# Ordering of the Pool engine's half-partition context remainder against the softmax normalisation before it in the attention pipeline

A Trainium2 kernel in raw Bass, reviewed for correctness before it was run.

## The reference

~~~python
import numpy as np
import jax
import jax.numpy as jnp
def _softmax(x, axis=-1):
    return jax.nn.softmax(x, axis=axis)
def _gelu(x):
    return jax.nn.gelu(x, approximate=True)
def _silu(x):
    return jax.nn.silu(x)
def _sigmoid(x):
    return jax.nn.sigmoid(x)
def _layernorm(x, axis=-1, eps=1e-05):
    m = jnp.mean(x, axis=axis, keepdims=True)
    v = jnp.var(x, axis=axis, keepdims=True)
    return (x - m) / jnp.sqrt(v + eps)
def _scatter_add(tgt, idx, src, axis=0):
    return tgt.at[idx].add(src)
def _segment_sum(src, seg, n):
    return jax.ops.segment_sum(src, seg, n)
kernel_name = 'mk_xattn_seq_d1_seqx_r4_1e631f'
def setup_inputs(seed: int=0):
    np.random.seed(seed)
    _w = jnp.asarray
    def _rec_inputs():
        import jax
        import jax.numpy as jnp
        _rk = jax.random.key(seed)
        x = 7.22e-05 + 1 * jax.random.normal(jax.random.fold_in(_rk, 1), (32, 256, 256), jnp.float32)
        _lenS = 256 - jax.random.randint(jax.random.fold_in(_rk, 7), (32,), 0, max(1, 256 // 4) + 1, jnp.int32)
        _lenS2 = 256 - jax.random.randint(jax.random.fold_in(_rk, 8), (32,), 0, max(1, 256 // 4) + 1, jnp.int32)
        _ctx_768P = jax.random.normal(jax.random.fold_in(_rk, 11), (32, 16, 192), jnp.float32)
        _ctx_768c = jax.random.dirichlet(jax.random.fold_in(_rk, 511), 0.3 * jnp.ones((16,), jnp.float32), (32, 256))
        _ctx_768t = jnp.einsum('bsk,bkd->bsd', _ctx_768c, _ctx_768P)
        _ctx_768t = _ctx_768t * jax.lax.rsqrt(jnp.mean(jnp.square(_ctx_768t)) + 1e-12) * 0.953939
        ctx_768 = -0.00055796 + 0.999787 * (_ctx_768t + 0.3 * jax.random.normal(jax.random.fold_in(_rk, 611), (32, 256, 192), jnp.float32))
        return (x, ctx_768)
    x, ctx_768 = _rec_inputs()
    def _L0_xattn_setup():
        import jax, jax.numpy as jnp
        import numpy as np
        D_MODEL = 256
        D_COND = 192
        N_HEADS = 16
        D_HEAD = 64
        D_ATTN = N_HEADS * D_HEAD
        D_FF = 4 * D_MODEL
        def _layernorm(x, g, b, eps=1e-05):
            mu = jnp.mean(x, axis=-1, keepdims=True)
            var = jnp.var(x, axis=-1, keepdims=True)
            return (x - mu) * jax.lax.rsqrt(var + eps) * g + b
        def _attention(xq, xkv, wq, wk, wv, wo, bo):
            B, S, _ = xq.shape
            T = xkv.shape[1]
            q = (xq @ wq).reshape(B, S, N_HEADS, D_HEAD)
            k = (xkv @ wk).reshape(B, T, N_HEADS, D_HEAD)
            v = (xkv @ wv).reshape(B, T, N_HEADS, D_HEAD)
            scale = D_HEAD ** (-0.5)
            attn = jnp.einsum('bihd,bjhd->bhij', q, k) * scale
            attn = jax.nn.softmax(attn, axis=-1)
            out = jnp.einsum('bhij,bjhd->bihd', attn, v).reshape(B, S, D_ATTN)
            return out @ wo + bo
        key = jax.random.key(seed)
        ks = jax.random.split(key, 16)
        B, S, T = (8, 256, 64)
        n = jax.random.normal
        inp = {'x': n(ks[0], (B, S, D_MODEL), jnp.float32), 'cond_emb': n(ks[1], (B, T, D_COND), jnp.float32), 'ln1_g': jnp.ones((D_MODEL,), jnp.float32), 'ln1_b': jnp.zeros((D_MODEL,), jnp.float32), 'ln2_g': jnp.ones((D_MODEL,), jnp.float32), 'ln2_b': jnp.zeros((D_MODEL,), jnp.float32), 'ln3_g': jnp.ones((D_MODEL,), jnp.float32), 'ln3_b': jnp.zeros((D_MODEL,), jnp.float32), 'sa_wq': n(ks[2], (D_MODEL, D_ATTN), jnp.float32) * D_MODEL ** (-0.5), 'sa_wk': n(ks[3], (D_MODEL, D_ATTN), jnp.float32) * D_MODEL ** (-0.5), 'sa_wv': n(ks[4], (D_MODEL, D_ATTN), jnp.float32) * D_MODEL ** (-0.5), 'sa_wo': n(ks[5], (D_ATTN, D_MODEL), jnp.float32) * D_ATTN ** (-0.5), 'sa_bo': jnp.zeros((D_MODEL,), jnp.float32), 'ca_wq': n(ks[6], (D_MODEL, D_ATTN), jnp.float32) * D_MODEL ** (-0.5), 'ca_wk': n(ks[7], (D_COND, D_ATTN), jnp.float32) * D_COND ** (-0.5), 'ca_wv': n(ks[8], (D_COND, D_ATTN), jnp.float32) * D_COND ** (-0.5), 'ca_wo': n(ks[9], (D_ATTN, D_MODEL), jnp.float32) * D_ATTN ** (-0.5), 'ca_bo': jnp.zeros((D_MODEL,), jnp.float32), 'ff_w1': n(ks[10], (D_MODEL, 2 * D_FF), jnp.float32) * D_MODEL ** (-0.5), 'ff_b1': jnp.zeros((2 * D_FF,), jnp.float32), 'ff_w2': n(ks[11], (D_FF, D_MODEL), jnp.float32) * D_FF ** (-0.5), 'ff_b2': jnp.zeros((D_MODEL,), jnp.float32)}
        return inp
    _L0_xattn_all = _L0_xattn_setup()
    _L0_xattn_in = {k: v for k, v in _L0_xattn_all.items() if k in ('ln1_g', 'ln1_b', 'ln2_g', 'ln2_b', 'ln3_g', 'ln3_b', 'sa_wq', 'sa_wk', 'sa_wv', 'sa_wo', 'sa_bo', 'ca_wq', 'ca_wk', 'ca_wv', 'ca_wo', 'ca_bo', 'ff_w1', 'ff_b1', 'ff_w2', 'ff_b2')}
    del _L0_xattn_all
    return {'x': x, 'ctx_768': ctx_768, 'L0_xattn_ln1_g': _L0_xattn_in['ln1_g'], 'L0_xattn_ln1_b': _L0_xattn_in['ln1_b'], 'L0_xattn_ln2_g': _L0_xattn_in['ln2_g'], 'L0_xattn_ln2_b': _L0_xattn_in['ln2_b'], 'L0_xattn_ln3_g': _L0_xattn_in['ln3_g'], 'L0_xattn_ln3_b': _L0_xattn_in['ln3_b'], 'L0_xattn_sa_wq': _L0_xattn_in['sa_wq'], 'L0_xattn_sa_wk': _L0_xattn_in['sa_wk'], 'L0_xattn_sa_wv': _L0_xattn_in['sa_wv'], 'L0_xattn_sa_wo': _L0_xattn_in['sa_wo'], 'L0_xattn_sa_bo': _L0_xattn_in['sa_bo'], 'L0_xattn_ca_wq': _L0_xattn_in['ca_wq'], 'L0_xattn_ca_wk': _L0_xattn_in['ca_wk'], 'L0_xattn_ca_wv': _L0_xattn_in['ca_wv'], 'L0_xattn_ca_wo': _L0_xattn_in['ca_wo'], 'L0_xattn_ca_bo': _L0_xattn_in['ca_bo'], 'L0_xattn_ff_w1': _L0_xattn_in['ff_w1'], 'L0_xattn_ff_b1': _L0_xattn_in['ff_b1'], 'L0_xattn_ff_w2': _L0_xattn_in['ff_w2'], 'L0_xattn_ff_b2': _L0_xattn_in['ff_b2']}
def reference(x, ctx_768, L0_xattn_ln1_g, L0_xattn_ln1_b, L0_xattn_ln2_g, L0_xattn_ln2_b, L0_xattn_ln3_g, L0_xattn_ln3_b, L0_xattn_sa_wq, L0_xattn_sa_wk, L0_xattn_sa_wv, L0_xattn_sa_wo, L0_xattn_sa_bo, L0_xattn_ca_wq, L0_xattn_ca_wk, L0_xattn_ca_wv, L0_xattn_ca_wo, L0_xattn_ca_bo, L0_xattn_ff_w1, L0_xattn_ff_b1, L0_xattn_ff_w2, L0_xattn_ff_b2):
    import jax
    import jax.numpy as jnp
    def _L0_xattn_ref(x, cond_emb, ln1_g, ln1_b, ln2_g, ln2_b, ln3_g, ln3_b, sa_wq, sa_wk, sa_wv, sa_wo, sa_bo, ca_wq, ca_wk, ca_wv, ca_wo, ca_bo, ff_w1, ff_b1, ff_w2, ff_b2):
        import jax, jax.numpy as jnp
        import numpy as np
        D_MODEL = 256
        D_COND = 192
        N_HEADS = 16
        D_HEAD = 64
        D_ATTN = N_HEADS * D_HEAD
        D_FF = 4 * D_MODEL
        def _layernorm(x, g, b, eps=1e-05):
            mu = jnp.mean(x, axis=-1, keepdims=True)
            var = jnp.var(x, axis=-1, keepdims=True)
            return (x - mu) * jax.lax.rsqrt(var + eps) * g + b
        def _attention(xq, xkv, wq, wk, wv, wo, bo):
            B, S, _ = xq.shape
            T = xkv.shape[1]
            q = (xq @ wq).reshape(B, S, N_HEADS, D_HEAD)
            k = (xkv @ wk).reshape(B, T, N_HEADS, D_HEAD)
            v = (xkv @ wv).reshape(B, T, N_HEADS, D_HEAD)
            scale = D_HEAD ** (-0.5)
            attn = jnp.einsum('bihd,bjhd->bhij', q, k) * scale
            attn = jax.nn.softmax(attn, axis=-1)
            out = jnp.einsum('bhij,bjhd->bihd', attn, v).reshape(B, S, D_ATTN)
            return out @ wo + bo
        h = _layernorm(x, ln1_g, ln1_b)
        x = _attention(h, h, sa_wq, sa_wk, sa_wv, sa_wo, sa_bo) + x
        h = _layernorm(x, ln2_g, ln2_b)
        x = _attention(h, cond_emb, ca_wq, ca_wk, ca_wv, ca_wo, ca_bo) + x
        h = _layernorm(x, ln3_g, ln3_b)
        p = h @ ff_w1 + ff_b1
        a, gate = (p[..., :D_FF], p[..., D_FF:])
        h = a * jax.nn.gelu(gate, approximate=False) @ ff_w2 + ff_b2
        return h + x
    x = _L0_xattn_ref(x, ctx_768, L0_xattn_ln1_g, L0_xattn_ln1_b, L0_xattn_ln2_g, L0_xattn_ln2_b, L0_xattn_ln3_g, L0_xattn_ln3_b, L0_xattn_sa_wq, L0_xattn_sa_wk, L0_xattn_sa_wv, L0_xattn_sa_wo, L0_xattn_sa_bo, L0_xattn_ca_wq, L0_xattn_ca_wk, L0_xattn_ca_wv, L0_xattn_ca_wo, L0_xattn_ca_bo, L0_xattn_ff_w1, L0_xattn_ff_b1, L0_xattn_ff_w2, L0_xattn_ff_b2)
    return x
_drawn_inputs = setup_inputs
def setup_inputs(seed=0):
    import zlib
    import numpy as np
    out = dict(_drawn_inputs(seed))
    spreads = {'L0_xattn_ln1_g': (1.0, 0.2),
     'L0_xattn_ln1_b': (0.0, 0.1),
     'L0_xattn_ln2_g': (1.0, 0.2),
     'L0_xattn_ln2_b': (0.0, 0.356),
     'L0_xattn_ln3_g': (1.0, 0.2),
     'L0_xattn_ln3_b': (0.0, 0.1),
     'L0_xattn_sa_bo': (0.0, 0.1),
     'L0_xattn_ca_bo': (0.0, 0.1),
     'L0_xattn_ff_b1': (0.0, 0.1),
     'L0_xattn_ff_b2': (0.0, 0.1)}
    factors = {}
    for name, (base, spread) in spreads.items():
        noise = np.random.default_rng([zlib.crc32(name.encode()), seed]).standard_normal(out[name].shape)
        drawn = base * np.exp(spread * noise) if base else spread * noise
        out[name] = jnp.asarray(drawn.astype(out[name].dtype))
    for name, factor in factors.items():
        out[name] = (out[name] * factor).astype(out[name].dtype)
    return out
~~~

## The kernel before

This version failed with a data race:

~~~text
RaceCondition: Serialization hazard (Pool instruction with Q7 core 4 reading SBUF partitions 64-79 then Pool instruction with Q7 core 0 reading SBUF partitions 64-79): the earlier instruction is Pool instruction #427 and engine Pool is only synchronized with Pool instructions through #425 when the current instruction issues; two Q7 cores both reading, or both writing, the same 16 SBUF partitions at the same time can corrupt data and hang the Pool engine (seen on trn2 hardware). Make the Pool engine wait for the earlier instruction's completion before it issues the current one.
Earlier instruction:
I-7679 :  PL TensorTensor wait:S[at_inv_done]>=254 out=[dt.float32@probs_set+1024:[[2048, 128], [1, 1024]]] in=[dt.float32@probs_set+1024:[[2048, 128], [1, 1024]], dt.float32@row_inv_set+4:[[16, 128], [1, 4], [0, 256]]] op=AluOpType.mult  update:S[at_norm_done]++1
Current instruction:
I-7681 :  PL TensorTensor wait:S[at_ctx_hi]>=1 out=[dt.float32r@hT_hi_set+66304:[[1024, 64], [1, 256]]] in=[dt.float32@ctx_in_set+33024:[[512, 64], [1, 256]], dt.float32@hT_hi_set+66304:[[1024, 64], [1, 256]]] op=AluOpType.subtract  update:S[at_ctx_lo]++1
~~~

Parts that the change does not touch are left out, as marked.

~~~python
from contextlib import ExitStack
from concourse import mybir
F32 = mybir.dt.float32
F32R = mybir.dt.float32r
ALU = mybir.AluOpType
ACT = mybir.ActivationFunctionType
AX_X = mybir.AxisListType.X
P = 128
D = 256
DK = D // P
S = 256
IT = S // P
H = 16
DH = 64
DA = H * DH
PAIRS = H // 2
HALF = PAIRS // 2
STEPS = PAIRS // 2
RING = 4
BLK = 32
NB = P // BLK
ROWS = 2 * IT
BANKS = 3
MOVES = 16 * NB * NB
STAGES = 4
EPS = 1e-5
SCALE = DH ** -0.5
DFF = 4 * D
FT = DFF // P
WCOLS = 2048
FILL, START, STEADY, LAST, DRAIN = ("nxt",), ("cur", "nxt"), ("prv", "cur", "nxt"), ("prv", "cur"), ("prv",)
LEFT, RIGHT = slice(0, DH), slice(DH, 2 * DH)
STEP_UNITS = (
# ... lines 34 to 38 left out
ORDER = [user for step in STEP_UNITS for user in step]
# ... lines 40 to 84 left out
PIECES = (("qk", 0), ("v", 0), ("qk", 2), ("qk", 4), ("v", 1), ("qk", 6), ("wo", 0), ("wo", 1))
# ... lines 86 to 97 left out
def block_kernel(nc, x, ctx, ln1_g, ln1_b, ln2_g, ln2_b, ln3_g, ln3_b, sa_wq, sa_wk, sa_wv, sa_wo, sa_bo,
                 ca_wq, ca_wk, ca_wv, ca_wo, ca_bo, ff_w1, ff_b1, ff_w2, ff_b2, out):
    B = x.shape[0]
    DC = ca_wk.shape[0]
    stack = ExitStack()
    with stack:
        def sb(name, shape, dt=F32):
            return stack.enter_context(nc.sbuf_tensor(name, shape, dt))
        def psum(name, shape):
            return stack.enter_context(nc.psum_tensor(name, shape, F32))
        def sem(name):
            return stack.enter_context(nc.semaphore(name))
        x_sa = nc.dram_tensor("x_sa_dram", (B, S, D), F32).ap()
        x_ca = nc.dram_tensor("x_ca_dram", (B, S, D), F32).ap()
        rows_t = nc.dram_tensor("rows_t_dram", (D, S), F32).ap()
# ... lines 113 to 150 left out
        hid = probs[:, 0, 0:2, :]
        a_hi = sb("a_hi", [P, PAIRS, S], F32R)
        a_lo = sb("a_lo", [P, PAIRS, S], F32R)
        gate = probs[:, 1, 0:2, :]
        row_blocks = blocks[:, 0, 0, 0:2, :].rearrange("p a (e r) -> p (a e) r", r=IT * BLK)
        rows_in = pT[:, 0, 0, 0:DK, :]
        PARAMS = 16 * 8
# ... lines 158 to 193 left out
        class Attention(NormSemaphores):
            def __init__(self, name):
# ... lines 196 to 208 left out
                self.inv_done = sem(f"{name}_inv_done")
                self.norm_done = sem(f"{name}_norm_done")
                self.blocks_done = sem(f"{name}_blocks_done")
                self.o_full = sem(f"{name}_o_full")
# ... lines 213 to 216 left out
            def bank_free(self, eng, t, unit):
                user = user_before(t, unit, 2 * B)
                if user:
                    (kind, *rest), b = user
                    if kind == "qk":
                        at_least(eng, self.qk_lo, b * PAIRS + rest[0] + 1)
                    elif kind == "v":
                        at_least(eng, self.v_done, b * 4 + 2 * rest[0] + rest[1] + 1)
# ... lines 225 to 244 left out
        SCALES = (SCALE, 1.0, 1.0, 1.0)
        TOTAL = 2 * B
# ... lines 247 to 299 left out
        def _(sp):
# ... lines 301 to 347 left out
            def move_blocks(b, n, home):
                freed, ready = b * STEPS + n - 1, b * PAIRS + 2 * n + 2
                if not isinstance(b, int):
                    freed, ready = sp.to_reg(freed), sp.to_reg(ready)
# ... lines 352 to 405 left out
        def _(pe):
# ... lines 407 to 412 left out
            def scores(t, m):
                g = t * PAIRS + m
                r = m % RING
                if m % 2 == 0:
# ... lines 417 to 546 left out
        def _(act):
            def split_piece(p):
                i = p % len(PIECES)
                act.wait_ge(piece_ld[i], 16 * len(columns(PIECES[i])[0]))
                if p >= len(PIECES):
                    act.wait_ge(ca_ld, 16 * 8)
                    kind, j = PIECES[i]
                    if kind == "qk":
                        act.wait_ge(at.qk_full, (B - 1) * PAIRS + j + 2)
                    elif kind == "v":
                        act.wait_ge(at.v_full, 4 * (B - 1) + 2 * j + 2)
# ... lines 558 to 582 left out
            def exponentials(t, m):
                act.wait_ge(at.max_done, t * PAIRS + m + 1)
                at_least(act, at.blocks_done, t * PAIRS + m - 1)
                for r in range(ROWS):
                    op = nc.scalar.activation(probs[:, m % 2, r, :], s_ps[:, m % 2, r // IT, r % IT * S:(r % IT + 1) * S],
# ... lines 588 to 595 left out
            def move_blocks(b, n, home):
                act.wait_ge(at.blocks_done, b * PAIRS + 2 * n + 2)
                at_least(act, at.o_full, b * STEPS + n - 1)
                for i in range(pass_of(b, home).by_act):
# ... lines 600 to 613 left out
            def split_unit(t, unit, part):
                b = batch_of(t, part)
                bank = unit_ps[:, bank_of(unit), :]
                if unit[0] == "qk":
                    act.wait_ge(at.qk_full, b * PAIRS + unit[1] + 1)
                    nc.scalar.copy(qk_hi[:, unit[1] % RING, :, :],
                                   bank.rearrange("p (a s) -> p a s", a=2)).then_inc(at.qk_hi, 1)
                elif unit[0] == "v":
                    _, c, jt = unit
                    act.wait_ge(at.v_full, 4 * b + 2 * c + jt + 1)
                    at_least(act, at.o_full, b * STEPS - 2 + 2 * c)
                    nc.scalar.copy(v_f[:, jt, c * PAIRS:(c + 1) * PAIRS, :],
                                   bank.rearrange("p (h d) -> p h d", d=DH)).then_inc(at.v_done, 1)
            def attention_iteration(t, parts, home):
# ... lines 628 to 685 left out
        def _(dve):
# ... lines 687 to 705 left out
            def normalise(ph, b):
                dve.wait_ge(ph.stats_done, b + 1)
                dve.wait_ge(ph.rstd_ready, b + 1)
                for it in range(IT):
                    op = nc.vector.tensor_scalar(x_n[:, it, :], x_ln[:, it, :], mean_var[:, it, 0:1], rstd[:, it:it + 1],
                                                 ALU.subtract, ALU.mult)
                op.then_inc(ph.ln_done, 1)
            def scale_shift(ph, k, src):
                return nc.vector.tensor_scalar(hT[:, k, :], src, ln_gain[:, ph.norm, k:k + 1], ln_bias[:, ph.norm, k:k + 1],
                                               ALU.mult, ALU.add)
            def maxima(t, m):
                dve.wait_ge(at.s_full, t * PAIRS + m + 1)
                nc.vector.tensor_reduce(neg_max[:, m % RING, :], s_ps[:, m % 2, :, :].rearrange("p h (i j) -> p (h i) j", j=S),
                                        AX_X, ALU.max, negate=True).then_inc(at.max_done, 1)
            def invert_sums(t, m):
                dve.wait_ge(at.exp_done, t * PAIRS + m + 1)
                nc.vector.reciprocal(row_inv[:, m % RING, :], row_sum[:, m % RING, :]).then_inc(at.inv_done, 1)
            def transpose_blocks(t, m, home):
                n = m // 2
                dve.wait_ge(at.norm_done, t * PAIRS + m + 1)
                b, k = two_steps_before(t, n)
                if m % 2 == 0 and not (isinstance(b, int) and b < 0):
                    dve.wait_ge(*landed(b, k, home))
                nc.vector.transpose(blocks[:, n % 2, m % 2, :, :].rearrange("p b (j r c) -> p r j b c", j=IT, c=BLK),
                                    probs[:, m % 2, :, :].rearrange("p r (j b c) -> p r j b c", j=IT, c=BLK)
                                    ).then_inc(at.blocks_done, 1)
            def attended_lo(b, n):
                dve.wait_ge(at.a_hi_done, b * STEPS + n + 1)
                nc.vector.tensor_tensor(a_lo[:, 2 * n:2 * n + 2, :], o_ps[:], f32(a_hi[:, 2 * n:2 * n + 2, :]),
                                        ALU.subtract).then_inc(at.a_lo_done, 1)
            def qk_remainders(b, m):
                dve.wait_ge(at.qk_hi, b * PAIRS + m + 1)
                nc.vector.tensor_tensor(qk_lo[:, m % RING, :, :],
                                        unit_ps[:, bank_of(("qk", m)), :].rearrange("p (a s) -> p a s", a=2),
                                        f32(qk_hi[:, m % RING, :, :]), ALU.subtract).then_inc(at.qk_lo, 1)
            def scale_inputs(b, home):
                dve.wait_ge(at.x_full, b + 1)
                at_least(dve, at.x_lo, b)
                for k in range(DK):
                    op = scale_shift(pass_of(b, home), k, unit_ps[:, bank_of(("x",)), k * S:(k + 1) * S])
                op.then_inc(at.h_done, 1)
            def x_remainder(b):
                dve.wait_ge(at.x_hi, b + 1)
                nc.vector.tensor_tensor(hT_lo[:, 0, :, :], hT[:], f32(hT_hi[:, 0, :, :]), ALU.subtract).then_inc(at.x_lo, 1)
            def context_remainder(b):
                dve.wait_ge(at.ctx_hi, b - ca.first + 1)
                nc.vector.tensor_tensor(hT_lo[:, 1, 0, :], ctx_in[:, 0, :], f32(hT_hi[:, 1, 0, :]), ALU.subtract).then_inc(at.ctx_lo, 1)
            def project_out(b, half):
                dve.wait_ge(at.wo_full, 2 * b + half + 1)
                if half == 0:
                    dve.wait_ge(at.xrb_done, b + 1)
                    at_least(dve, at.stored, 16 * b)
                else:
                    dve.wait_ge(at.wo_done, 2 * b + 1)
                other = x_out if half else x_rb
                nc.vector.tensor_tensor(x_out[:], unit_ps[:, bank_of(("wo", half)), :].rearrange("p (i d) -> p i d", d=D),
                                        other[:], ALU.add).then_inc(at.wo_done, 1)
            def attention_iteration(t, parts, home):
                norm = next_norm(t, parts, home)
                if isinstance(t, int) and t == 1:
                    dve.wait_ge(param_ld, PARAMS)
                for n in range(STEPS):
                    pairs = [(batch_of(t, part), unit[1]) for unit, part in STEP_UNITS[n] if unit[0] == "qk" and part in parts]
                    if n == 1 and norm:
                        dve.wait_ge(norm[0].bn_done, norm[2] + 1)
                    if "cur" in parts:
                        maxima(t, 2 * n)
                    if behind := moved(t, n, parts):
                        transpose_blocks(behind[0], 2 * behind[1] + 1, home)
                    if "cur" in parts:
                        maxima(t, 2 * n + 1)
                    if n == 1 and norm:
                        norm_moments(norm[0])
                    if n == 3 and parts == FILL:
                        x_remainder(t + 1)
                    if n != 1 or parts == FILL:
                        for p in lo_first(t, n):
                            split_piece(p)
                    if "cur" in parts:
                        invert_sums(t, 2 * n)
                    if n == 2 and "nxt" in parts:
                        if parts == FILL:
                            dve.wait_ge(norm_ld, 16 * 2)
                        scale_inputs(t + 1, home)
                    for pair in pairs[:1]:
                        qk_remainders(*pair)
                    if behind := attended_before(t, n, parts):
                        attended_lo(*behind)
                    if n == 0 and norm:
                        norm_statistics(norm[0], norm[2])
                    if "cur" in parts:
                        invert_sums(t, 2 * n + 1)
                    for pair in pairs[1:]:
                        qk_remainders(*pair)
                    if n == 1 and parts != FILL:
                        for p in lo_first(t, n):
                            split_piece(p)
                    if "cur" in parts:
                        transpose_blocks(t, 2 * n, home)
                    if n == 2 and "nxt" in parts and parts != FILL:
                        x_remainder(t + 1)
                        if pass_of(t + 1, home).has_ctx:
                            context_remainder(t + 1)
                    if n % 2 and "prv" in parts:
                        project_out(t - 1, n // 2)
                    for p in lo_last(t, n):
                        split_piece(p)
                    for k in ff_splits(parts, n):
                        split_ff_weight(k)
            over_attention(dve, attention_iteration)
            def gated(t, m):
                g = t * FT + m
                dve.wait_ge(ff.gate_done, g + 1)
                at_least(dve, ff.u_lo, g - 1)
                nc.vector.scalar_tensor_tensor(hid[:, m % 2, :], s_ps[:, m % 4 // 2, m % 2, 0:S], b1_col[:, m:m + 1],
                                               gate[:, m % 2, :], ALU.add, ALU.mult).then_inc(ff.hid_done, 1)
            def transpose_rows(b):
                at_least(dve, ff.rows_st, 16 * NB * (b - 2))
                nc.vector.transpose(row_blocks.rearrange("p e (i r) -> p i e r", i=IT),
                                    x_n[:].rearrange("p i (e c) -> p i e c", c=BLK)).then_inc(ff.row_blocks, 1)
            def scale_rows(b):
                dve.wait_ge(ff.rows_ld, 16 * (b - 1))
                for k in range(DK):
                    op = nc.vector.tensor_scalar(hT[:, k, :].rearrange("p (q r i) -> p q i r", q=NB, i=IT),
                                                 rows_in[:, k, :].rearrange("p (q i r) -> p q i r", q=NB, i=IT),
                                                 ln_gain[:, 2, k:k + 1], ln_bias[:, 2, k:k + 1], ALU.mult, ALU.add)
                op.then_inc(ff.h_done, 1)
            def rows_lo(b, side):
                dve.wait_ge(ff.x_hi, b + 1)
                nc.vector.tensor_tensor(hT_lo[:, side, :, :], hT[:], f32(hT_hi[:, side, :, :]), ALU.subtract).then_inc(ff.x_lo, 1)
            def iteration(t, parts, parity):
                for m in range(FT):
                    if m == 1 and parts == START:
                        dve.wait_ge(ff.bn_done, t + 2)
                    if m == FT - 1 and rows_ahead(t, parts):
                        dve.wait_ge(ff.bn_done, t + 3)
                    if m == FT - 1 and by_blocks(t, parts):
                        rows_lo(t + 1, 1 - parity)
                    if "cur" in parts:
                        gated(t, m)
                    if m == 0 and parts == START:
                        norm_statistics(ff, 1)
                    if m == 0 and by_blocks(t, parts):
                        dve.wait_ge(ff.x_full, 2)
                        normalise(ff, t + 1)
                        transpose_rows(t + 1)
                    if m == 1 and parts == START:
                        norm_moments(ff)
                    if m == 1 and "prv" in parts:
                        dve.wait_ge(ff.xrb_done, t)
                        for it, bank in enumerate((unit_ps[:, 0, :], unit_ps[:, 1, :])):
                            dve.wait_ge(ff.w2_full, IT * (t - 1) + it + 1)
                            nc.vector.tensor_tensor(x_out[:, it, :], bank[:, 0:D], x_rb[:, it, :], ALU.add).then_inc(ff.y_done, 1)
                    if m == 3 and parts == START:
                        normalise(ff, 1)
                    if m == FT - 4 and parts in (FILL, START):
                        dve.wait_ge(ff.x_full, t + 2)
                        for k in range(DK):
                            op = scale_shift(ff, k, unit_ps[:, 2, k * S:(k + 1) * S])
                        op.then_inc(ff.h_done, 1)
                    if m == FT - 3 and by_blocks(t, parts):
                        scale_rows(t + 1)
                    if m == FT - 2 and parts in (FILL, START):
                        rows_lo(t + 1, 1 - parity)
                    if m == FT - 2 and rows_ahead(t, parts):
                        norm_statistics(ff, t + 2)
                    if m == FT - 1 and rows_ahead(t, parts):
                        norm_moments(ff)
            over_batches(dve, B, iteration)
        @block.gpsimd
        def _(pool):
            nc.gpsimd.memset(neg_half[:], -0.5).then_inc(const_ready, 1)
            nc.gpsimd.memset(eps[:], EPS).then_inc(const_ready, 1)
            nc.gpsimd.memset(zero[:], 0.0).then_inc(const_ready, 1)
            nc.gpsimd.memset(ident[:], 0.0).then_inc(ident_zero, 1)
            pool.wait_ge(ident_zero, 1)
            nc.gpsimd.affine_select(out=ident[:], in_=ident[:], compare_op=ALU.not_equal, fill=1.0, base=0,
                                    pattern=[[-1, P]], channel_multiplier=1).then_inc(const_ready, 1)
            pool.wait_ge(const_ready, 4)
            def deviation(ph, b):
                pool.wait_ge(ph.stats_done, b + 1)
                nc.gpsimd.tensor_tensor(var_eps[:], mean_var[:, :, 1], eps[:], ALU.add).then_inc(ph.eps_done, 1)
                nc.gpsimd.tensor_tensor(neg_mean[:], zero[:], mean_var[:, :, 0], ALU.subtract).then_inc(ph.eps_done, 1)
                pool.wait_ge(ph.eps_done, 3 * b + 2)
                nc.gpsimd.tensor_tensor(rstd[:], var_eps[:], neg_half[:], ALU.pow).then_inc(ph.eps_done, 1)
                pool.wait_ge(ph.eps_done, 3 * b + 3)
                nc.gpsimd.tensor_tensor(ln_shift[:], neg_mean[:], rstd[:], ALU.mult).then_inc(ph.rstd_ready, 1)
            def residual(ph, b, bias):
                pool.wait_ge(ph.res_ld, 16 * (b + 1))
                if ph is not ff:
                    at_least(pool, ph.wo_done, 2 * b - 1)
                nc.gpsimd.tensor_tensor(x_rb[:], x_res[:], out_bias[:, bias:bias + 1, :].broadcast_to([P, IT, D]),
                                        ALU.add).then_inc(ph.xrb_done, 1)
            def normalise(t, m):
                pool.wait_ge(at.inv_done, t * PAIRS + m + 1)
                nc.gpsimd.tensor_tensor(probs[:, m % 2, :, :], probs[:, m % 2, :, :],
                                        row_inv[:, m % RING, :].unsqueeze(2).broadcast_to([P, ROWS, S]),
                                        ALU.mult).then_inc(at.norm_done, 1)
            def context_remainders(b):
                c = b - ca.first
                pool.wait_ge(at.ctx_hi, c + 1)
                nc.gpsimd.tensor_tensor(hT_hi[RIGHT, 1, 1, :], ctx_in[RIGHT, 1, :], f32(hT_hi[RIGHT, 1, 1, :]),
                                        ALU.subtract).then_inc(at.ctx_lo, 1)
                pool.wait_ge(at.ctx_lo, 2 * c + 2)
            def attention_iteration(t, parts, home):
                norm = next_norm(t, parts, home)
                if isinstance(t, int) and t == 1:
                    pool.wait_ge(param_ld, PARAMS)
                for n in range(STEPS):
                    if "prv" in parts and n == 1:
                        residual(at, t - 1, pass_of(t - 1, home).norm)
                    if n == 1 and norm:
                        deviation(norm[0], norm[2])
                    if "cur" in parts:
                        normalise(t, 2 * n)
                        normalise(t, 2 * n + 1)
                    if n == 2 and "nxt" in parts and pass_of(t + 1, home).has_ctx:
                        context_remainders(t + 1)
            over_attention(pool, attention_iteration)
            def hidden_lo(t, m):
                pool.wait_ge(ff.u_hi, t * FT + m + 1)
                nc.gpsimd.tensor_tensor(a_lo[:, m, :], hid[:, m % 2, :], f32(a_hi[:, m, :]), ALU.subtract).then_inc(ff.u_lo, 1)
            def iteration(t, parts, parity):
                for m in range(FT):
                    if "cur" in parts:
                        hidden_lo(t, m)
                    if m == 5 and "cur" in parts:
                        residual(ff, t, 2)
                    if m == 1 and parts == START:
                        deviation(ff, 1)
                    if m == FT - 1 and rows_ahead(t, parts):
                        deviation(ff, t + 2)
            over_batches(pool, B, iteration)
_INS = ["x", "ctx_768"] + ["L0_xattn_" + n for n in (
    "ln1_g ln1_b ln2_g ln2_b ln3_g ln3_b sa_wq sa_wk sa_wv sa_wo sa_bo ca_wq ca_wk ca_wv ca_wo ca_bo "
    "ff_w1 ff_b1 ff_w2 ff_b2").split()]
def kernel(**inputs):
    import numpy as _np
    import concourse.bacc as _bacc
    from concourse import mybir as _mybir
    from concourse.bass_utils import run_bass_kernel_spmd as _run
    nc = _bacc.Bacc("TRN2", target_bir_lowering=False, num_devices=1)
    arrays, args = {}, []
    for name in _INS:
        a = _np.asarray(inputs[name])
        if name == "ctx_768":
            a = a.transpose(0, 2, 1)
            a = _np.concatenate([a, a[:, P:]], axis=1)
        a = _np.ascontiguousarray(a)
        arrays[f"in_{name}_dram"] = a
        args.append(nc.dram_tensor(f"in_{name}_dram", a.shape, _mybir.dt.from_np(a.dtype), kind="ExternalInput").ap())
    shape = arrays["in_x_dram"].shape
    args.append(nc.dram_tensor("out_dram", shape, F32, kind="ExternalOutput").ap())
    block_kernel(nc, *args)
    r = _run(nc, [arrays], core_ids=[0])
    return r.results[0]["out_dram"]
~~~

## The change

The Pool engine computes the low-order part of the last 64 context rows in place on partitions 64-127 of `hT_hi`, between full-width softmax normalisations. A 64-partition Pool instruction gives those partitions to different Q7 cores than a 128-partition one does. The change therefore makes the Pool engine wait until all normalisations issued so far, through pair 5 of the current batch, have completed before it starts the remainder. The existing wait on `at.ctx_lo` keeps the same order on the other side, before the next normalisation.

~~~diff
--- before.py
+++ after.py
@@ -902,8 +902,9 @@
                                         row_inv[:, m % RING, :].unsqueeze(2).broadcast_to([P, ROWS, S]),
                                         ALU.mult).then_inc(at.norm_done, 1)
             def context_remainders(b):
                 c = b - ca.first
+                pool.wait_ge(at.norm_done, (b - 1) * PAIRS + 6)
                 pool.wait_ge(at.ctx_hi, c + 1)
                 nc.gpsimd.tensor_tensor(hT_hi[RIGHT, 1, 1, :], ctx_in[RIGHT, 1, :], f32(hT_hi[RIGHT, 1, 1, :]),
                                         ALU.subtract).then_inc(at.ctx_lo, 1)
                 pool.wait_ge(at.ctx_lo, 2 * c + 2)
~~~

## The check

The check is the build for the chip, then a run in the instruction-level simulator with its race detector on. The run must end, and the outputs must be finite and agree with the reference within bounds. The ways it can end:

A. it passes
B. a data race: two accesses to the same memory (SBUF, PSUM or DRAM) that nothing orders, a PSUM bank conflict among them
C. a semaphore race: a wait that different increments can meet, or an increment or clear that is not ordered with a wait and can change what the wait sees
D. deadlock or hang: instructions wait on each other for ever, whether the build finds the cycle, the simulator stops, or the run times out
E. NaN or inf turns up in an output or on the way
F. wrong values: finite, but they differ from the reference by more than the check allows
G. a read of memory that was never written or still holds another tile's data, or an access out of bounds
H. the build refuses the kernel: no space, an operand or instruction that the hardware rules do not allow, or a check of the builder such as low-precision accumulation
I. the chip stops the program with an error

## The review, before the run

**The reported hazard.** The earlier instruction writes `probs_set+1024` and reads `row_inv_set+4`. That is `m % 2 = 1` and `m % RING = 1`, so m = 5. Its wait `inv_done>=254` is `t * PAIRS + m + 1` with t = 31. The current instruction is the first `context_remainders` call, with b = 32 and c = 0, on partitions 64-127. Core 4 serves partitions 64-79 in the first instruction and core 0 serves them in the second, so program order alone is not enough. The Trainium skill's GPSIMD Engine Reference likewise says that consecutive Pool instructions are not a barrier between cores.

**The new count.** `normalise(t, m)` is the only visible place that increments `at.norm_done`, once per call. The call order at n = 2 is `normalise(t, 4)`, `normalise(t, 5)`, `context_remainders(t + 1)`. At that point `t * 8 + 6` increments have been issued. The wait is `(b - 1) * PAIRS + 6` with b = t + 1, the same number: 254 for t = 31 and 502 for t = 62. It needs every increment so far, so pairs 4 and 5 are both complete. Pool work through #425 was already ordered, which covers `residual` and `deviation` from n = 1.

**Leaving the small instruction.** `pool.wait_ge(at.ctx_lo, 2 * c + 2)` follows it. Each batch contributes one increment from DVE `context_remainder` and one from Pool, so 2c + 2 needs both. `normalise(t, 6)` cannot start while cores 0-3 still hold partitions 64-127.

**Other Pool instructions.** The visible Pool block is complete. The steady-state operations `normalise`, `residual`, `deviation` and `hidden_lo` use full partition ranges, so each core keeps its own partitions. The dependent chain inside `deviation` has waits on `eps_done`, and setup waits for `const_ready` 4. No second partial-range instruction appears.

**Trips without "cur".** If a FILL trip called `context_remainders`, the six normalisations would not exist. FILL prepares batch 0, a self-attention batch, and `has_ctx` should hold only from `ca.first` = 32. The reported t = 31 and `ctx_hi>=1` agree. Batches 32 to 63 are all prepared in trips with "cur".

**Deadlock.** The new wait depends only on earlier Pool work. Those normalisations need `inv_done` up to t*8+6, and DVE issues both inversions before `transpose_blocks(t, 4)`. DVE's own increment of `ctx_lo` comes later in n = 2, after that transpose and `x_remainder`. Neither needs a later Pool instruction: the transpose needs `norm_done` t*8+5. No visible cycle exists.

**Semaphore race on `ctx_lo`.** Two engines increment it. DVE's next increment needs `ctx_hi` c + 2. ACT should give that only after PE has finished with the previous context planes, which itself should need 2c + 2. The PE and ACT lines for this are not shown.

**Data.** Pool reads `ctx_in[RIGHT, 1, :]` and rewrites `hT_hi[RIGHT, 1, 1, :]`. DVE reads `hT_hi[:, 1, 0, :]` and writes `hT_lo[:, 1, 0, :]`, so they are disjoint. Offsets 33024 = 64*512 + 256 and 66304 = 64*1024 + 768 match the intended slices. The host concatenation `a[:, P:]` duplicates rows 128-191, so RIGHT holds a real copy and the subtraction gives the low part. All operands start at partition 64.

**Expressions and build.** `b * PAIRS + m + 1` with b = t + 1 and `b - ca.first` are already used as wait values. The new expression has the same form, and two waits before one Pool instruction already occur in `residual`.

**Least trusted place.** The cross-attention half after t = 31 lies beyond where the earlier run stopped. The PE wait on `ctx_lo`, the reload of `ctx_in`, and the weight layout matching the duplicated rows are all out of view. A second fault there would show as a race or as wrong values. Nothing visible points to one.

Chances: A 0.74, B 0.11, C 0.03, D 0.04, E 0.01, F 0.04, G 0.01, H 0.01, I 0.01.

Forecast: A.

## The result

The version failed with a data race.

~~~text
RaceCondition: Single-core race (core 0)
READ(x_n) without proper synchronization with prior op WRITE(x_n) which is DVE instruction #2969, but this READ is only synchronized with DVE instructions through #2967.
Prior Instruction I-7244 : DVE TensorScalarPtr wait:S[ff_rstd_ready]>=R[DVE_tmp_7240] out=[dt.float32@x_n_set:[[512, 128], [1, 256]]] in=[dt.float32@x_ln_set:[[512, 128], [1, 256]], dt.float32@mean_var_set:[[4, 128], [1, 1]], dt.float32@rstd_set:[[2, 128], [1, 1]]] op0=AluOpType.subtract reverse0=False op1=AluOpType.mult reverse1=False apply_transpose=False is_tensor_scalar_addr=False is_scalar_tensor_tensor=False is_tensor_tensor_scan=False negate_second_output=False 
Current Instruction I-7251 : DVE StreamTranspose wait:S[ff_rows_st]>=R[DVE_tmp_7248] out=[dt.float32@blocks_set:[[4096, 128], [32, 2], [64, 8], [1, 32]]] in=[dt.float32@x_n_set:[[512, 128], [1, 512]]]  update:S[ff_row_blocks]++1
~~~

## The repair

A later version passed the same check. Against the failing version:

~~~diff
--- before.py
+++ after.py
@@ -814,18 +814,19 @@
                         split_ff_weight(k)
             over_attention(dve, attention_iteration)
             def gated(t, m):
                 g = t * FT + m
                 dve.wait_ge(ff.gate_done, g + 1)
                 at_least(dve, ff.u_lo, g - 1)
                 nc.vector.scalar_tensor_tensor(hid[:, m % 2, :], s_ps[:, m % 4 // 2, m % 2, 0:S], b1_col[:, m:m + 1],
                                                gate[:, m % 2, :], ALU.add, ALU.mult).then_inc(ff.hid_done, 1)
             def transpose_rows(b):
+                dve.wait_ge(ff.ln_done, b + 1)
                 at_least(dve, ff.rows_st, 16 * NB * (b - 2))
                 nc.vector.transpose(row_blocks.rearrange("p e (i r) -> p i e r", i=IT),
                                     x_n[:].rearrange("p i (e c) -> p i e c", c=BLK)).then_inc(ff.row_blocks, 1)
             def scale_rows(b):
                 dve.wait_ge(ff.rows_ld, 16 * (b - 1))
                 for k in range(DK):
                     op = nc.vector.tensor_scalar(hT[:, k, :].rearrange("p (q r i) -> p q i r", q=NB, i=IT),
                                                  rows_in[:, k, :].rearrange("p (q i r) -> p q i r", q=NB, i=IT),
                                                  ln_gain[:, 2, k:k + 1], ln_bias[:, 2, k:k + 1], ALU.mult, ALU.add)
~~~

## Why

The race is in the feed-forward phase of the Vector engine, not in the code that was changed.

In `iteration`, a block-transpose trip makes two calls back to back:

`normalise(ff, t + 1)`
`transpose_rows(t + 1)`

`normalise` writes `x_n` with two `tensor_scalar` instructions, one per `it`. Only the second carries an increment, `op.then_inc(ph.ln_done, 1)`. `transpose_rows` then reads all of `x_n` with `nc.vector.transpose`. Its only wait is `at_least(dve, ff.rows_st, 16 * NB * (b - 2))`. By its name and count, that wait concerns the DRAM stores of earlier transposed rows, so it protects the output `row_blocks`. It says nothing about the write of `x_n` for this batch.

The message matches. The prior instruction writes `x_n_set` at offset 0, 256 columns, with `mean_var_set` and `rstd_set` at offset 0, which is `it = 0`. It waits on `ff_rstd_ready` and carries no update. The current instruction is the `StreamTranspose` that waits on `ff_rows_st` and reads 512 columns of `x_n_set`, both halves. The Vector engine is known complete only through #2967, and the write is #2969.

A reading that fits these numbers is as follows. The wait on `rstd_ready` proves completion up to `norm_moments`, because the Pool `deviation` waits for `stats_done`. `gated(t, 0)` and the two `tensor_scalar` instructions come after that point, and no wait covers them. The bodies of `norm_moments` and `rows_ahead` are left out above, so this mapping of numbers is an inference.

The `it = 1` write has the same missing order, since the transpose reads that half too. The checker stopped at the first conflict.

The repair adds one line to `transpose_rows`: `dve.wait_ge(ff.ln_done, b + 1)`. The Vector engine now waits for the completion of its own last `tensor_scalar` before it issues the transpose. The increment sits on the `it = 1` instruction. The `it = 0` instruction precedes it in the same in-order queue, and the passing run accepts the one wait for both halves. This is a real ordering of producer and consumer, so it cures the fault and does not merely silence the check. The count `b + 1` needs one increment of `ff.ln_done` for each batch from 0 to b. The passing run shows that the value is reached, though the increment for batch 0 is not among the printed lines.

The Pool line of the change, `pool.wait_ge(at.norm_done, (b - 1) * PAIRS + 6)`, has nothing to do with this race. It touches neither `x_n` nor the Vector engine. The repair leaves it in place, and the version with both lines passes. The failing run no longer reports the Pool hazard and got as far as the feed-forward transpose, so that line did its own work.

The wait was already missing in the version before. That run stopped at the Pool hazard in the attention phase and reported nothing from the feed-forward phase. The waits in the message hold register values, so they do not by themselves show which loop trip raised it.

## On a chip

Harm on a chip is possible but not shown for this pair. The Trainium skill's page "VectorE: DVE Perf Modes" says that the pipeline drain does not make a same-engine read after write safe, and reports stale tail columns when a read directly follows the write, though one intervening Vector instruction removed it. Here the reported `it = 0` write has the `it = 1` write between, while the `it = 1` write directly precedes the transpose, which by its access pattern reads the other 256 columns first; this shape has no measurement shown.

## The review in hindsight

The analysis of the changed line was right: the count equals every normalisation issued, and the run went past that point. The fault lies in the scope of the closing judgement, whose "there" is the cross-attention half: "A second fault there would show as a race or as wrong values. Nothing visible points to one."

The review noted that the earlier run had stopped at t = 31, but the least trusted place it then named was only the cross-attention half, with lines out of view. It checked same-engine order for the Pool block alone. The feed-forward loop of the Vector block is printed, apart from the bodies of `norm_statistics`, `norm_moments` and the schedule helpers, and the review does not trace it or discuss its same-engine order.

Reading `normalise` and `transpose_rows` in sequence would have shown the fault. One writes `x_n` and increments `ln_done`. The next reads `x_n` and waits only on `rows_st`. No Vector line shown waits on `ln_done`.

The same block gives a contrast: `project_out` has `dve.wait_ge(at.wo_done, 2 * b + 1)`, where the Vector engine waits on its own increment before it reads `x_out` again. That is a visible sign that this kernel must order Vector reads after Vector writes by semaphore. The chance of 0.11 for B was too low for code that no shown run had reached.

## What to carry to other kernels

When a change clears a race that stopped the run early, treat everything after that point as unchecked and read it as new code. For each instruction that reads a buffer, find the semaphore wait or the explicit drain that covers the last write, also when the same engine made that write: program order on the Vector engine is not a completion wait. A wait on some other semaphore just before the read, such as one that protects the output buffer, does not count unless its value can be reached only after that write has completed.
